# A change to a kernel

A Trainium2 kernel in Tile for eight cores. Each change is traced through the code before it is run; then its result is given, and at the end why.

## The inputs

From the reference program:

~~~python
kernel_name = 'mk_seq_preln_d1_jaxref_r8_923712'
_drawn_inputs = setup_float32
def setup_float32(seed: int=0):
    np.random.seed(seed)
    _w = jnp.asarray
    def _L0_attn_setup():
        import jax, jax.numpy as jnp
        import numpy as np
        D_MODEL = 128
        D_STATE = 16
        D_CONV = 4
        EXPAND = 2
        D_INNER = EXPAND * D_MODEL
        DT_RANK = (D_MODEL + 15) // 16
        BATCH = 2
        SEQLEN = 256
        key = jax.random.key(0)
        ks = jax.random.split(key, 8)
        s = lambda k, shape, scale: jax.random.normal(k, shape, dtype=jnp.float32) * scale
        return {'x': s(ks[0], (BATCH, SEQLEN, D_MODEL), 1.0), 'W_in': s(ks[1], (D_MODEL, 2 * D_INNER), D_MODEL ** (-0.5)), 'conv_w': s(ks[2], (D_INNER, 1, D_CONV), 0.3), 'conv_b': jnp.zeros((D_INNER,), dtype=jnp.float32), 'W_x': s(ks[3], (D_INNER, DT_RANK + 2 * D_STATE), D_INNER ** (-0.5)), 'W_dt': s(ks[4], (DT_RANK, D_INNER), 2.0 * DT_RANK ** (-0.5)), 'b_dt': s(ks[5], (D_INNER,), 0.1), 'A_log': jnp.log(jnp.tile(jnp.arange(1, D_STATE + 1, dtype=jnp.float32), (D_INNER, 1))), 'D': jnp.ones((D_INNER,), dtype=jnp.float32), 'W_out': s(ks[6], (D_INNER, D_MODEL), D_INNER ** (-0.5))}
    _L0_attn_in = _L0_attn_setup()
    def _L0_ffn_setup():
        import jax, jax.numpy as jnp
        import numpy as np
        B, T, C = (4, 256, 128)
        E, FF, TOPK = (8, 256, 2)
        key = jax.random.key(0)
        k1, k2, k3, k4 = jax.random.split(key, 4)
        s_in = 1.0 / np.sqrt(C)
        s_ff = 1.0 / np.sqrt(FF)
        return {'x': jax.random.normal(k1, (B, T, C), dtype=jnp.float32), 'gate_w': jax.random.normal(k2, (E, C), dtype=jnp.float32) * s_in, 'w1': jax.random.normal(k3, (E, FF, C), dtype=jnp.float32) * s_in, 'w2': jax.random.normal(k4, (E, C, FF), dtype=jnp.float32) * s_ff}
    _L0_ffn_in = _L0_ffn_setup()
    _d = {'L0_attn_x': _L0_attn_in['x'], 'L0_attn_W_in': _L0_attn_in['W_in'], 'L0_attn_conv_w': _L0_attn_in['conv_w'], 'L0_attn_conv_b': _L0_attn_in['conv_b'], 'L0_attn_W_x': _L0_attn_in['W_x'], 'L0_attn_W_dt': _L0_attn_in['W_dt'], 'L0_attn_b_dt': _L0_attn_in['b_dt'], 'L0_attn_A_log': _L0_attn_in['A_log'], 'L0_attn_D': _L0_attn_in['D'], 'L0_attn_W_out': _L0_attn_in['W_out'], 'L0_ffn_gate_w': _L0_ffn_in['gate_w'], 'L0_ffn_w1': _L0_ffn_in['w1'], 'L0_ffn_w2': _L0_ffn_in['w2']}
    _x0 = _d['L0_attn_x']
    _d['L0_attn_x'] = jax.random.normal(jax.random.fold_in(jax.random.key(0), 1), (32, 256, 128), dtype=_x0.dtype)
    del _x0
    return _d
def setup_float32(seed=0):
    import zlib
    import numpy as np
    out = dict(_drawn_inputs(seed))
    spreads = {'L0_attn_conv_b': (0.0, 0.1), 'L0_attn_D': (1.0, 0.2)}
    factors = {'L0_attn_b_dt': 3.332}
    for name, (base, spread) in spreads.items():
        noise = np.random.default_rng([zlib.crc32(name.encode()), seed]).standard_normal(out[name].shape)
        drawn = base * np.exp(spread * noise) if base else spread * noise
        out[name] = jnp.asarray(drawn.astype(out[name].dtype))
    for name, factor in factors.items():
        out[name] = (out[name] * factor).astype(out[name].dtype)
    return out
def setup_inputs():
    return {k: jnp.asarray(v).astype(jnp.bfloat16) for k, v in setup_float32(0).items()}
~~~

## The kernel

This version passes the check below.

~~~python
import concourse.bass as bass
import concourse.tile as tile
from concourse import mybir
from contextlib import ExitStack
F32 = mybir.dt.float32
BF = mybir.dt.bfloat16
AF = mybir.ActivationFunctionType
ALU = mybir.AluOpType
ET = mybir.EngineType
PSUM = bass.MemoryType.PSUM
NE = 8
NS = 16
UNITS = [(0, 2), (2, 1), (3, 1)]
def tok(ap, j):
    base = (j // 2) * 256
    return ap[:, base + j % 2:base + 256:2]
def input_shard_spec():
    return {"L0_attn_x": (("core_a", "core_b", "hbm"), None, None)}
def kernel(tc, ins, outs):
    nc = tc.nc
    out = outs[0]
    x_d = ins["L0_attn_x"]
    groups = [list(range(8))]
    nu = len(UNITS)
    with ExitStack() as es:
        cp = es.enter_context(tc.sbuf_pool(name="const", bufs=1))
        hp = es.enter_context(tc.sbuf_pool(name="head", bufs=2))
        wp = es.enter_context(tc.sbuf_pool(name="work", bufs=2))
        dp = es.enter_context(tc.tile_pool(name="dscr", bufs=1, space=bass.MemoryType.DRAM))
        pb = es.enter_context(tc.tile_pool(name="pb", bufs=3, space=PSUM))
        py = es.enter_context(tc.tile_pool(name="py", bufs=2, space=PSUM))
        pm = es.enter_context(tc.tile_pool(name="pm", bufs=3, space=PSUM))
        x_sb = {}
        for u, (s0, ns) in enumerate(UNITS):
            x_sb[u] = cp.tile([128, 2 * ns, 128], BF, name=f"x{u}")
        def load_x(u, eng):
            s0, ns = UNITS[u]
            eng.dma_start(out=x_sb[u][:].rearrange("p (s j) c -> p s (j c)", j=2),
                          in_=x_d[s0:s0 + ns, :, :].rearrange("s (p j) c -> p s (j c)", j=2))
        load_x(0, nc.sync)
        cwr = cp.tile([128, 256, 4], BF, name="cwr")
        nc.scalar.dma_start(out=cwr[:], in_=ins["L0_attn_conv_w"][:, :, :].rearrange("d o k -> (o d k)").partition_broadcast(128).rearrange("p (d k) -> p d k", k=4))
        w_in = cp.tile([128, 512], BF, name="w_in")
        nc.sync.dma_start(out=w_in[:], in_=ins["L0_attn_W_in"][:, :])
        a_log = cp.tile([128, 2, NS], BF, name="a_log")
        nc.scalar.dma_start(out=a_log[:], in_=ins["L0_attn_A_log"][:, :].rearrange("(j p) n -> p j n", p=128))
        smb = cp.tile([6, 128], BF, name="smb")
        for i, k in enumerate(["L0_attn_conv_b", "L0_attn_b_dt", "L0_attn_D"]):
            nc.sync.dma_start(out=smb[2 * i:2 * i + 2, :], in_=ins[k][:].rearrange("(j p) -> j p", p=128))
        w_x = cp.tile([128, 2, 40], BF, name="w_x")
        nc.sync.dma_start(out=w_x[:], in_=ins["L0_attn_W_x"][:, :].rearrange("(j p) n -> p j n", p=128))
        w_dt = cp.tile([8, 256], BF, name="w_dt")
        nc.sync.dma_start(out=w_dt[:], in_=ins["L0_attn_W_dt"][:, :])
        load_x(1, nc.sync)
        load_x(2, nc.sync)
        w_out = cp.tile([128, 2, 128], BF, name="w_out")
        nc.sync.dma_start(out=w_out[:], in_=ins["L0_attn_W_out"][:, :].rearrange("(j p) c -> p j c", p=128))
        gw = cp.tile([8, 128], BF, name="gw")
        nc.sync.dma_start(out=gw[:], in_=ins["L0_ffn_gate_w"][:, :])
        w1 = cp.tile([128, NE, 2, 128], BF, name="w1")
        w2 = cp.tile([128, NE, 256], BF, name="w2")
        ones = cp.tile([128, 128], BF, name="ones")
        nc.vector.memset(ones[:], 1.0)
        ident = cp.tile([128, 128], BF, name="ident")
        nc.gpsimd.affine_select(out=ident[:], in_=ones[:], pattern=[[1, 128]], compare_op=ALU.is_equal,
                                fill=0.0, base=0, channel_multiplier=-1)
        mhalf = cp.tile([128, 4], F32, name="mhalf")
        nc.vector.memset(mhalf[:], -0.5)
        eps = cp.tile([128, 1], F32, name="eps")
        nc.vector.memset(eps[:], 1e-5)
        sm = cp.tile([128, 3, 2], F32, name="sm")
        negA = cp.tile([128, 2, NS], F32, name="negA")
        expA = cp.tile([128, 2, NS], F32, name="expA")
        wk = [cp.tile([128, 4, 128], BF, name=f"wk{i}") for i in range(2)]
        dD = cp.tile([128, 2, 128], BF, name="dD")
        gT = cp.tile([128, 8], BF, name="gT")
        w1T = cp.tile([128, NE, 256], BF, name="w1T")
        w2T = cp.tile([128, NE, 2, 128], BF, name="w2T")
        S = {}
        for u, (s0, ns) in enumerate(UNITS):
            S[u] = dict(ntt=2 * ns, T=256 * ns, ns=ns, s0=s0, G=2 // ns)
        def ln_stats(u, src, tag, on_act):
            ntt = S[u]["ntt"]
            st = wp.tile([128, ntt, 6], F32, name="st", tag="st" + tag)
            mv = wp.tile([128, ntt, 2], F32, name="mv", tag="mv" + tag)
            for j in range(ntt):
                nc.vector.bn_stats(out=st[:, j, :], in_=src[:, j, :])
            for j in range(ntt):
                nc.vector.bn_aggr(out=mv[:, j, :], in_=st[:, j, :])
            rs = wp.tile([128, ntt], F32, name="rstd", tag="rstd" + tag)
            if on_act:
                nc.scalar.activation(out=rs[:], in_=mv[:, :, 1], func=AF.Ln, bias=eps[:])
                nc.scalar.activation(out=rs[:], in_=rs[:], func=AF.Exp, scale=-0.5)
            else:
                nc.vector.tensor_scalar(out=rs[:], in0=mv[:, :, 1], scalar1=1e-5, scalar2=None, op0=ALU.add)
                nc.gpsimd.tensor_tensor(out=rs[:], in0=rs[:], in1=mhalf[:, 0:ntt], op=ALU.pow)
            return mv, rs
        def ln_apply(u, src, dst, mv, rs):
            for j in range(S[u]["ntt"]):
                nc.vector.tensor_scalar(out=dst[:, j, :], in0=src[:, j, :], scalar1=mv[:, j, 0:1],
                                        scalar2=rs[:, j:j + 1], op0=ALU.subtract, op1=ALU.mult)
        def head_a(u):
            d = S[u]
            ntt, ns = d["ntt"], d["ns"]
            mv, rs = ln_stats(u, x_sb[u], "a", u == 0)
            yield
            yield
            xln = hp.tile([128, ntt, 128], BF, name="xln", tag="xln", bufs=1)
            ln_apply(u, x_sb[u], xln, mv, rs)
            yield
            xT = hp.tile([128, ns, 260], BF, name="xT")
            nc.gpsimd.memset(xT[:, :, 0:4], 0.0)
            ps = pm.tile([128, ns, 256], BF, name="ps_t", tag="mm")
            for j in range(ntt):
                nc.tensor.transpose(ps[:, j // 2, (j % 2) * 128:(j % 2) * 128 + 128], xln[:, j, :], ident[:])
            yield
            nc.vector.tensor_copy(xT[:, :, 4:260].rearrange("p s (q j) -> p s j q", j=2), ps[:].rearrange("p s (j q) -> p s j q", j=2))
            d["xT"] = xT
        def head_u(u):
            d = S[u]
            ntt, T, ns, xT = d["ntt"], d["T"], d["ns"], d["xT"]
            uu = d["u"] = hp.tile([128, 2, T], BF, name=f"uu{u}", bufs=1)
            d["rs"] = hp.tile([128, 2, T], BF, name=f"rs{u}", bufs=1)
            for dt in range(2):
                ps = pm.tile([128, T], F32, name="ps_c", tag="mm")
                for k in range(4):
                    nc.tensor.matmul(ps[:].rearrange("p (s t) -> p s t", s=ns), lhsT=wk[dt][:, k, :],
                                     rhs=xT[:, :, 1 + k:257 + k], start=(k == 0), stop=(k == 3))
                nc.scalar.activation(out=uu[:, dt, :], in_=ps[:], func=AF.Silu, bias=sm[:, 0, dt:dt + 1])
                yield
        def head_r(u):
            d = S[u]
            T, ns = d["T"], d["ns"]
            for dt in range(2):
                ps = pm.tile([128, T], F32, name="ps_r", tag="mm")
                nc.tensor.matmul(ps[:].rearrange("p (s t) -> p s t", s=ns), lhsT=w_in[:, 256 + dt * 128:384 + dt * 128],
                                 rhs=d["xT"][:, :, 4:260], start=True, stop=True)
                nc.scalar.activation(out=d["rs"][:, dt, :], in_=ps[:], func=AF.Silu)
                yield
        def head_x(u):
            d = S[u]
            ntt, T, uu = d["ntt"], d["T"], d["u"]
            ps = pm.tile([40, T], F32, name="ps_x", tag="mm")
            for dt in range(2):
                nc.tensor.matmul(ps[:], lhsT=w_x[:, dt, :], rhs=uu[:, dt, :], start=(dt == 0), stop=(dt == 1))
            psb = pm.tile([128, ntt, NS], F32, name="ps_B", tag="mm")
            for j in range(ntt):
                for dt in range(2):
                    nc.tensor.matmul(psb[:, j, :], lhsT=tok(uu[:, dt, :], j), rhs=w_x[:, dt, 8:24],
                                     start=(dt == 0), stop=(dt == 1))
            yield
            dbc = d["dbc"] = hp.tile([40, T], BF, name="dbc")
            nc.vector.tensor_copy(dbc[:], ps[:])
            bt = d["bt"] = hp.tile([128, ntt, NS], BF, name="bt")
            nc.vector.tensor_copy(bt[:], psb[:])
            scr = dp.tile([NS, T], BF, name=f"scr{u}")
            nc.sync.dma_start(out=scr[:], in_=dbc[24:40, :])
            crep = d["crep"] = hp.tile([128, NS, T], BF, name=f"crep{u}", bufs=1)
            for q in range(4):
                nc.sync.dma_start(out=crep[:, 4 * q:4 * q + 4, :], in_=scr[4 * q:4 * q + 4, :].partition_broadcast(128))
            d["diag"] = hp.tile([128, ntt, NS, 128], BF, name=f"diag{u}", bufs=1)
            yield
        def head_d(u):
            d = S[u]
            T, dbc = d["T"], d["dbc"]
            dl = d["dl"] = hp.tile([128, 2, T], BF, name=f"dl{u}", bufs=1)
            for dt in range(2):
                ps = pm.tile([128, T], F32, name="ps_d", tag="mm")
                nc.tensor.matmul(ps[:], lhsT=w_dt[:, dt * 128:(dt + 1) * 128], rhs=dbc[0:8, :], start=True, stop=True)
                nc.scalar.activation(out=dl[:, dt, :], in_=ps[:], func=AF.Softplus, bias=sm[:, 1, dt:dt + 1])
                yield
        def head_e(u):
            d = S[u]
            ntt, T, ns, dl = d["ntt"], d["T"], d["ns"], d["dl"]
            du = hp.tile([128, 2, T], BF, name="du", tag="du", bufs=1)
            duT = d["duT"] = hp.tile([128, ntt, 256], BF, name=f"duT{u}", bufs=1)
            pst = pm.tile([128, ntt, 256], BF, name="ps_t2", tag="mm")
            for dt in range(2):
                nc.vector.tensor_tensor(out=du[:, dt, :], in0=dl[:, dt, :], in1=d["u"][:, dt, :], op=ALU.mult)
                for j in range(ntt):
                    nc.tensor.transpose(pst[:, j, dt * 128:(dt + 1) * 128], tok(du[:, dt, :], j), ident[:])
            for s in range(2):
                if s < ns:
                    nc.vector.memset(dl[:, :, s * 256:s * 256 + 1], 1e30)
            yield
            nc.vector.tensor_copy(duT[:], pst[:])
            d["yg"] = hp.tile([128, 2, T], BF, name="yg")
            yield
        load = dict(v=0.0, p=0.0)
        def diag(u, n0, n1):
            d = S[u]
            for j in range(d["ntt"]):
                nc.gpsimd.affine_select(out=d["diag"][:, j, n0:n1, :], in_=d["bt"][:, j, n0:n1, None].to_broadcast([128, n1 - n0, 128]),
                                        pattern=[[0, n1 - n0], [1, 128]], compare_op=ALU.is_equal, fill=0.0, base=0,
                                        channel_multiplier=-1)
                load["p"] += 0.1 + 0.12 * (n1 - n0)
                yield
        def diag_all(u, step):
            for n0 in range(0, NS, step):
                yield from diag(u, n0, n0 + step)
        STEPS = []
        for u in range(nu):
            for dt in range(2):
                for n in range(0, NS, S[u]["G"]):
                    STEPS.append((u, dt, n))
        NSTEP = len(STEPS)
        first = {u: min(i for i, s in enumerate(STEPS) if s[0] == u) for u in range(nu)}
        at_, bt_, ht_, hct, yt = {}, {}, {}, {}, {}
        eptr = [0]
        def exps_to(g):
            while eptr[0] < min(g, NSTEP) and "dl" in S[STEPS[eptr[0]][0]]:
                u, dt, n = STEPS[eptr[0]]
                d = S[u]
                T, G = d["T"], d["G"]
                a = wp.tile([128, G, T], F32, name="a", tag="a", bufs=16)
                for i in range(G):
                    nc.scalar.activation(out=a[:, i, :], in_=d["dl"][:, dt, :], func=AF.Exp, scale=negA[:, dt, n + i:n + i + 1])
                at_[eptr[0]] = a
                eptr[0] += 1
        def emit_b(g):
            if g >= NSTEP:
                return
            u, dt, n = STEPS[g]
            d = S[u]
            T, G = d["T"], d["G"]
            b = bt_[g] = pb.tile([128, 512], F32, name="b", tag="b")
            for i in range(G):
                for j in range(d["ntt"]):
                    nc.tensor.matmul(tok(b[:, i * T:(i + 1) * T], j), lhsT=d["duT"][:, j, dt * 128:(dt + 1) * 128],
                                     rhs=d["diag"][:, j, n + i, :], start=True, stop=True)
        def emit_scan(g):
            h = ht_[g] = wp.tile([128, 512], BF, name="h", tag="h", bufs=6)
            nc.vector.tensor_tensor_scan(out=h[:], data0=at_.pop(g)[:].rearrange("p g t -> p (g t)"), data1=bt_.pop(g)[:],
                                         initial=0.0, op0=ALU.mult, op1=ALU.add)
            load["v"] += 1.12
        def emit_hc(g):
            u, dt, n = STEPS[g]
            d = S[u]
            hc = hct[g] = wp.tile([128, 512], BF, name="hc", tag="hc", bufs=6)
            if load["p"] + 1.11 <= load["v"] + 1.5:
                eng = nc.gpsimd
                load["p"] += 1.11
            else:
                eng = nc.vector
                load["v"] += 0.34
            eng.tensor_tensor(out=hc[:], in0=ht_.pop(g)[:], in1=d["crep"][:, n:n + d["G"], :].rearrange("p g t -> p (g t)"), op=ALU.mult)
        def emit_y(g):
            u, dt, n = STEPS[g]
            d = S[u]
            T, G = d["T"], d["G"]
            if n == 0:
                yt[(u, dt)] = py.tile([128, T], F32, name="y", tag="y")
            y = yt[(u, dt)]
            hc = hct.pop(g)
            for i in range(G):
                nc.tensor.matmul(y[:], lhsT=ident[:], rhs=hc[:, i * T:(i + 1) * T], start=(n + i == 0), stop=False)
            if n + G == NS:
                nc.tensor.matmul(y[:], lhsT=dD[:, dt, :], rhs=d["u"][:, dt, :], start=False, stop=True)
        def emit_yg(g):
            u, dt, n = STEPS[g]
            d = S[u]
            if n + d["G"] == NS:
                nc.vector.tensor_tensor(out=d["yg"][:, dt, :], in0=yt.pop((u, dt))[:], in1=d["rs"][:, dt, :], op=ALU.mult)
                load["v"] += 0.6
        def tail_a(u):
            d = S[u]
            ntt, T = d["ntt"], d["T"]
            po = pm.tile([128, ntt, 128], F32, name="ps_o", tag="mm")
            for j in range(ntt):
                for dt in range(2):
                    nc.tensor.matmul(po[:, j, :], lhsT=tok(d["yg"][:, dt, :], j), rhs=w_out[:, dt, :],
                                     start=(dt == 0), stop=(dt == 1))
            yield
            x1 = d["x1"] = hp.tile([128, ntt, 128], F32, name="x1")
            nc.vector.tensor_tensor(out=x1[:], in0=po[:], in1=x_sb[u][:], op=ALU.add)
            mv, rs = ln_stats(u, x1, "b", False)
            load["v"] += 1.8
            yield
            yield
            xn = hp.tile([128, ntt, 128], BF, name="xn", tag="xln", bufs=1)
            ln_apply(u, x1, xn, mv, rs)
            load["v"] += 1.0
            yield
            ps = pm.tile([128, T], BF, name="ps_t3", tag="mm")
            for j in range(ntt):
                nc.tensor.transpose(ps[:, j * 128:(j + 1) * 128], xn[:, j, :], ident[:])
            yield
            xnT = d["xnT"] = hp.tile([128, T], BF, name="xnT")
            nc.vector.tensor_copy(xnT[:], ps[:])
            pr = pm.tile([128, ntt, NE], F32, name="ps_g", tag="mm")
            for j in range(ntt):
                nc.tensor.matmul(pr[:, j, :], lhsT=xnT[:, j * 128:(j + 1) * 128], rhs=gT[:], start=True, stop=True)
            yield
            sc = wp.tile([128, ntt, NE], F32, name="sc", tag="sc")
            nc.vector.tensor_copy(sc[:], pr[:])
            mx = wp.tile([128, ntt, 8], F32, name="mx", tag="mx")
            rp = wp.tile([128, ntt, 8], F32, name="rp", tag="rp")
            for j in range(ntt):
                nc.vector.max(out=mx[:, j, :], in_=sc[:, j, :])
            ms = wp.tile([128, ntt], F32, name="ms", tag="ms")
            nc.vector.tensor_tensor(out=ms[:], in0=mx[:, :, 0], in1=mx[:, :, 1], op=ALU.add)
            nc.vector.memset(mx[:, :, 2:8], 3e38)
            ex = wp.tile([128, ntt, NE], F32, name="ex", tag="ex")
            nc.vector.scalar_tensor_tensor(out=ex[:], in0=ms[:, :, None].to_broadcast([128, ntt, NE]), scalar=-0.5, in1=sc[:],
                                           op0=ALU.mult, op1=ALU.add)
            for j in range(ntt):
                nc.vector.match_replace(out=rp[:, j, :], in_to_replace=mx[:, j, :], in_values=sc[:, j, :], imm_value=-3e38)
            nc.vector.tensor_tensor(out=rp[:], in0=rp[:], in1=sc[:], op=ALU.not_equal)
            load["v"] += 2.0
            d.update(ex=ex, rp=rp)
            yield
        def gate(u):
            d = S[u]
            ex, rp = d["ex"], d["rp"]
            cw = d["cw"] = hp.tile([128, d["ntt"], NE], F32, name="cw")
            nc.scalar.activation(out=ex[:], in_=ex[:], func=AF.Tanh)
            yield
            nc.vector.tensor_scalar(out=ex[:], in0=ex[:], scalar1=0.5, scalar2=0.5, op0=ALU.mult, op1=ALU.add)
            nc.vector.tensor_tensor(out=cw[:], in0=ex[:], in1=rp[:], op=ALU.mult)
        def moe(u):
            d = S[u]
            ntt, T = d["ntt"], d["T"]
            acc = py.tile([128, ntt, 128], F32, name="acc", tag="y")
            gt = gate(u)
            next(gt)
            hs, pe, ye = {}, {}, {}
            for e in range(NE + 3):
                if e == 1:
                    for _ in gt:
                        pass
                if 2 <= e < NE + 2:
                    k = e - 2
                    ye[k] = wp.tile([128, ntt, 128], BF, name="ye", tag="ye", bufs=2)
                    nc.vector.tensor_tensor(out=ye[k][:], in0=pe.pop(k)[:], in1=d["cw"][:, :, k:k + 1].to_broadcast([128, ntt, 128]), op=ALU.mult)
                    load["v"] += 0.07 + 0.13 * ntt
                if 1 <= e < NE + 1:
                    k = e - 1
                    pe[k] = pm.tile([128, ntt, 128], F32, name="ps_e", tag="mm")
                    for j in range(ntt):
                        for f in range(2):
                            nc.tensor.matmul(pe[k][:, j, :], lhsT=hs[k][:, f, j * 128:(j + 1) * 128], rhs=w2T[:, k, f, :],
                                             start=(f == 0), stop=(f == 1))
                    hs.pop(k)
                if e < NE:
                    hs[e] = wp.tile([128, 2, T], BF, name="hs", tag="hs", bufs=3)
                    if T == 256:
                        ps = pm.tile([128, 2, T], F32, name="ps_h", tag="mm")
                        for f in range(2):
                            nc.tensor.matmul(ps[:, f, :], lhsT=w1T[:, e, f * 128:(f + 1) * 128], rhs=d["xnT"][:], start=True, stop=True)
                        nc.scalar.activation(out=hs[e][:], in_=ps[:], func=AF.Silu)
                    else:
                        for f in range(2):
                            ps = pm.tile([128, T], F32, name="ps_h", tag="mm")
                            nc.tensor.matmul(ps[:], lhsT=w1T[:, e, f * 128:(f + 1) * 128], rhs=d["xnT"][:], start=True, stop=True)
                            nc.scalar.activation(out=hs[e][:, f, :], in_=ps[:], func=AF.Silu)
                if e >= 3 or (e >= 2 and False):
                    k = e - 3
                    nc.tensor.matmul(acc[:], lhsT=ident[:], rhs=ye.pop(k)[:], start=(k == 0), stop=(k == NE - 1))
                yield
            ob = d["ob"] = hp.tile([128, ntt, 128], BF, name="ob")
            nc.vector.tensor_tensor(out=ob[:], in0=acc[:], in1=d["x1"][:], op=ALU.add)
            load["v"] += 0.6
        def send(u):
            d = S[u]
            ntt, ns, s0 = d["ntt"], d["ns"], d["s0"]
            ev = cp.tile([128, 8, ntt * 128], BF, name=f"ev{u}")
            ob = d["ob"]
            with tc.collective(replica_groups=groups, shared_outs=[ev[:]], sems=1) as cc:
                (rv,) = cc.sems
                cc.remote_dma_broadcast_einops(ev[:], ob[:].rearrange("p j c -> p (j c)"), remote_sem=rv, repeat="R p f -> S p R f")
                cc.wait_inc(rv, 16, acquire=[ev[:]])
            ov = out[:, :, :].rearrange("(r s) l c -> r s l c", r=8)
            for s in range(ns):
                nc.sync.dma_start(out=ov[:, s0 + s, :, :].rearrange("r (p j) c -> p r (j c)", j=2),
                                  in_=ev[:, :, s * 256:(s + 1) * 256])
        def setup_a():
            nc.scalar.preload_act_table_set("natural_log_exp_and_others")
            nc.scalar.activation(out=expA[:], in_=a_log[:], func=AF.Exp)
        def setup_b():
            nc.scalar.preload_act_table(AF.Silu)
            cv = cwr[:].rearrange("p d k -> p k d")
            nc.vector.tensor_tensor(out=wk[0][:], in0=cv[:, :, 0:128], in1=w_in[:, None, 0:128].to_broadcast([128, 4, 128]), op=ALU.mult)
            nc.gpsimd.tensor_tensor(out=wk[1][:], in0=cv[:, :, 128:256], in1=w_in[:, None, 128:256].to_broadcast([128, 4, 128]), op=ALU.mult)
        def setup_s():
            pg = pm.tile([128, 6], BF, name="ps_sm", tag="mm")
            nc.tensor.transpose(pg[:], smb[:], ident[0:6, 0:6])
            nc.vector.tensor_copy(sm[:].rearrange("p i j -> p (i j)"), pg[:])
        def setup_c():
            nc.sync.dma_start(out=w1[:], in_=ins["L0_ffn_w1"][:, :, :].rearrange("e (j p) c -> p e j c", p=128))
            nc.sync.dma_start(out=w2[:], in_=ins["L0_ffn_w2"][:, :, :].rearrange("e c f -> c e f"))
        def setup_w():
            pg = pm.tile([128, 8], BF, name="ps_gt", tag="mm")
            nc.tensor.transpose(pg[:], gw[:], ident[0:8, 0:8])
            nc.scalar.copy(gT[:], pg[:])
            yield
            for q in range(4):
                ps = pm.tile([128, 2, 256], BF, name="ps_w1", tag="mm")
                for i in range(2):
                    for f in range(2):
                        nc.tensor.transpose(ps[:, i, f * 128:(f + 1) * 128], w1[:, 2 * q + i, f, :], ident[:])
                nc.scalar.copy(w1T[:, 2 * q:2 * q + 2, :], ps[:])
                yield
            for q in range(4):
                ps = pm.tile([128, 2, 2, 128], BF, name="ps_w2", tag="mm")
                for i in range(2):
                    for f in range(2):
                        nc.tensor.transpose(ps[:, i, f, :], w2[:, 2 * q + i, f * 128:(f + 1) * 128], ident[:])
                nc.scalar.copy(w2T[:, 2 * q:2 * q + 2, :, :], ps[:])
                yield
        def chain(*gens):
            for gn in gens:
                yield from gn
        def run(gn):
            for _ in gn:
                pass
        def call(fn):
            fn()
            return
            yield
        def mk_burst_heads():
            for u in (1, 2):
                yield from head_a(u)
            yield "burst"
            yield from head_r(0)
            for u in (1, 2):
                yield from head_u(u)
                yield from head_r(u)
            for u in (1, 2):
                yield from head_x(u)
            for u in (1, 2):
                yield from head_d(u)
            yield "end"
            for u in (1, 2):
                yield from head_e(u)
        def mk_moe(u):
            yield from tail_a(u)
            yield "burst"
            yield from moe(u)
            yield "end"
            send(u)
        AHEAD = 13
        LY = 4
        with tc.manual_schedule(engines={ET.Activation, ET.PE, ET.DVE, ET.Pool}):
            setup_a()
            ha = head_a(0)
            next(ha)
            setup_b()
            for _ in ha:
                pass
            setup_s()
            run(head_u(0))
            run(head_x(0))
            setup_c()
            run(diag(0, 0, 2))
            run(head_d(0))
            nc.vector.tensor_scalar(out=negA[:], in0=expA[:], scalar1=-1.0, scalar2=None, op0=ALU.mult)
            for dt in range(2):
                nc.vector.tensor_scalar(out=dD[:, dt, :], in0=ident[:], scalar1=sm[:, 2, dt:dt + 1], scalar2=None, op0=ALU.mult)
            run(head_e(0))
            run(diag(0, 2, 4))
            load.update(v=0.0, p=2.0)
            tasks = []
            pool_bg = chain(*[diag(0, n0, n0 + 4) for n0 in (4, 8, 12)])
            burst = [False]
            emit_b(0)
            emit_b(1)
            pool_q = [pool_bg]
            bh = mk_burst_heads()
            sched = {0: [bh], 20: [setup_w()]}
            for u in range(1, nu):
                sched.setdefault(first[u] + LY + 2, []).append(mk_moe(u - 1))
            rate = {id(bh): 2}
            diag_started = set()
            g = 0
            while g < NSTEP + LY + 2:
                tasks += sched.get(g, [])
                if g < NSTEP and not burst[0]:
                    exps_to(g + AHEAD)
                for t in list(tasks):
                    for _ in range(rate.get(id(t), 1) if burst[0] else 1):
                        r = next(t, "done")
                        if r == "done":
                            tasks.remove(t)
                            break
                        elif r == "burst":
                            burst[0] = True
                            exps_to(g + 15)
                        elif r == "end":
                            burst[0] = False
                for u in (1, 2):
                    if "bt" in S[u] and u not in diag_started:
                        diag_started.add(u)
                        pool_q.append(diag_all(u, 4))
                emit_b(g + 2)
                if g < NSTEP:
                    exps_to(g + 1)
                    emit_scan(g)
                if 0 <= g - 1 < NSTEP:
                    emit_hc(g - 1)
                npc = 2 if g < 6 else 1
                for _ in range(npc):
                    while pool_q:
                        if next(pool_q[0], "done") == "done":
                            pool_q.pop(0)
                        else:
                            break
                if 0 <= g - LY < NSTEP:
                    emit_y(g - LY)
                if 0 <= g - LY - 1 < NSTEP:
                    emit_yg(g - LY - 1)
                g += 1
            for t in tasks:
                run(t)
            run(tail_a(nu - 1))
            run(moe(nu - 1))
            send(nu - 1)
~~~

## The check

Each version is built for the chip and then run in the instruction-level simulator with its race detector on. The run must end, and the outputs must be finite and agree with the reference within bounds. A version can fail by a data race, a semaphore race, a deadlock, NaN or inf, wrong values, a read of memory that it has not written, or a refusal by the build. The simulator fills memory that was never written with NaN and refuses most reads of bytes that still belong to an earlier tile. Tile gives a tile its slot at its first write; tiles of one tag take their slots in the order in which the code first writes them, while other ready work may be reordered; a deadlock over slots is found when the kernel is built. The race detector takes semaphore waits and drains, with what follows from them, as order. Queue order serves between TensorE's matmuls and transposes, except in the row-tile case below; on another engine it does not order a compute instruction's write after an earlier compute instruction's read, whatever the distance. It also counts as data races, when nothing orders them, two engines on one PSUM bank and 32-partition quadrant, reads included; two matmuls from different row tiles of one tiling mode into one bank and quadrant; and two Pool instructions in which different Q7 cores both read or both write the same 16 partitions, the cores being counted from each operand's start partition. A wait on an engine's compute instruction covers its earlier compute instructions. Most reads of SBUF or PSUM bytes last written under another tensor's name are refused, padding included.

## Change 1, to the kernel above

~~~diff
--- before.py
+++ after.py
@@ -10,7 +10,7 @@
 PSUM = bass.MemoryType.PSUM
 NE = 8
 NS = 16
-UNITS = [(0, 2), (2, 1), (3, 1)]
+UNITS = [(0, 1), (1, 2), (3, 1)]
 def tok(ap, j):
     base = (j // 2) * 256
     return ap[:, base + j % 2:base + 256:2]
@@ -76,6 +76,10 @@
         gT = cp.tile([128, 8], BF, name="gT")
         w1T = cp.tile([128, NE, 256], BF, name="w1T")
         w2T = cp.tile([128, NE, 2, 128], BF, name="w2T")
+        def warm(n):
+            ps = pm.tile([128, 128], F32, name="ps_w", tag="mm")
+            for i in range(n):
+                nc.tensor.matmul(ps[:], lhsT=ones[:], rhs=ones[:], start=True, stop=True)
         S = {}
         for u, (s0, ns) in enumerate(UNITS):
             S[u] = dict(ntt=2 * ns, T=256 * ns, ns=ns, s0=s0, G=2 // ns)
@@ -237,7 +241,7 @@
             u, dt, n = STEPS[g]
             d = S[u]
             hc = hct[g] = wp.tile([128, 512], BF, name="hc", tag="hc", bufs=6)
-            if load["p"] + 1.11 <= load["v"] + 1.5:
+            if g < NSTEP - 3 and load["p"] + 1.11 <= load["v"] + 1.5:
                 eng = nc.gpsimd
                 load["p"] += 1.11
             else:
@@ -317,13 +321,33 @@
             yield
             nc.vector.tensor_scalar(out=ex[:], in0=ex[:], scalar1=0.5, scalar2=0.5, op0=ALU.mult, op1=ALU.add)
             nc.vector.tensor_tensor(out=cw[:], in0=ex[:], in1=rp[:], op=ALU.mult)
-        def moe(u):
+        def moe(u, free=False):
             d = S[u]
             ntt, T = d["ntt"], d["T"]
+            ph, th = (pb, "b") if free else (pm, "mm")
             acc = py.tile([128, ntt, 128], F32, name="acc", tag="y")
             gt = gate(u)
             next(gt)
             hs, pe, ye = {}, {}, {}
+            def up(e):
+                hs[e] = wp.tile([128, 2, T], BF, name="hs", tag="hs", bufs=3)
+                if T == 256:
+                    ps = ph.tile([128, 2, T], F32, name="ps_h", tag=th)
+                    for f in range(2):
+                        nc.tensor.matmul(ps[:, f, :], lhsT=w1T[:, e, f * 128:(f + 1) * 128], rhs=d["xnT"][:], start=True, stop=True)
+                    nc.scalar.activation(out=hs[e][:], in_=ps[:], func=AF.Silu)
+                else:
+                    for f in range(2):
+                        ps = ph.tile([128, T], F32, name="ps_h", tag=th)
+                        nc.tensor.matmul(ps[:], lhsT=w1T[:, e, f * 128:(f + 1) * 128], rhs=d["xnT"][:], start=True, stop=True)
+                        nc.scalar.activation(out=hs[e][:, f, :], in_=ps[:], func=AF.Silu)
+            def down(k):
+                pe[k] = pm.tile([128, ntt, 128], F32, name="ps_e", tag="mm")
+                for j in range(ntt):
+                    for f in range(2):
+                        nc.tensor.matmul(pe[k][:, j, :], lhsT=hs[k][:, f, j * 128:(j + 1) * 128], rhs=w2T[:, k, f, :],
+                                         start=(f == 0), stop=(f == 1))
+                hs.pop(k)
             for e in range(NE + 3):
                 if e == 1:
                     for _ in gt:
@@ -333,27 +357,11 @@
                     ye[k] = wp.tile([128, ntt, 128], BF, name="ye", tag="ye", bufs=2)
                     nc.vector.tensor_tensor(out=ye[k][:], in0=pe.pop(k)[:], in1=d["cw"][:, :, k:k + 1].to_broadcast([128, ntt, 128]), op=ALU.mult)
                     load["v"] += 0.07 + 0.13 * ntt
+                if e < NE:
+                    up(e)
                 if 1 <= e < NE + 1:
-                    k = e - 1
-                    pe[k] = pm.tile([128, ntt, 128], F32, name="ps_e", tag="mm")
-                    for j in range(ntt):
-                        for f in range(2):
-                            nc.tensor.matmul(pe[k][:, j, :], lhsT=hs[k][:, f, j * 128:(j + 1) * 128], rhs=w2T[:, k, f, :],
-                                             start=(f == 0), stop=(f == 1))
-                    hs.pop(k)
-                if e < NE:
-                    hs[e] = wp.tile([128, 2, T], BF, name="hs", tag="hs", bufs=3)
-                    if T == 256:
-                        ps = pm.tile([128, 2, T], F32, name="ps_h", tag="mm")
-                        for f in range(2):
-                            nc.tensor.matmul(ps[:, f, :], lhsT=w1T[:, e, f * 128:(f + 1) * 128], rhs=d["xnT"][:], start=True, stop=True)
-                        nc.scalar.activation(out=hs[e][:], in_=ps[:], func=AF.Silu)
-                    else:
-                        for f in range(2):
-                            ps = pm.tile([128, T], F32, name="ps_h", tag="mm")
-                            nc.tensor.matmul(ps[:], lhsT=w1T[:, e, f * 128:(f + 1) * 128], rhs=d["xnT"][:], start=True, stop=True)
-                            nc.scalar.activation(out=hs[e][:, f, :], in_=ps[:], func=AF.Silu)
-                if e >= 3 or (e >= 2 and False):
+                    down(e - 1)
+                if e >= 3:
                     k = e - 3
                     nc.tensor.matmul(acc[:], lhsT=ident[:], rhs=ye.pop(k)[:], start=(k == 0), stop=(k == NE - 1))
                 yield
@@ -435,12 +443,13 @@
         def mk_moe(u):
             yield from tail_a(u)
             yield "burst"
-            yield from moe(u)
+            yield from moe(u, u == nu - 1)
             yield "end"
             send(u)
         AHEAD = 13
         LY = 4
         with tc.manual_schedule(engines={ET.Activation, ET.PE, ET.DVE, ET.Pool}):
+            warm(48)
             setup_a()
             ha = head_a(0)
             next(ha)
@@ -469,7 +478,7 @@
             sched = {0: [bh], 20: [setup_w()]}
             for u in range(1, nu):
                 sched.setdefault(first[u] + LY + 2, []).append(mk_moe(u - 1))
-            rate = {id(bh): 2}
+            rate = {id(bh): 3}
             diag_started = set()
             g = 0
             while g < NSTEP + LY + 2:
@@ -477,7 +486,7 @@
                 if g < NSTEP and not burst[0]:
                     exps_to(g + AHEAD)
                 for t in list(tasks):
-                    for _ in range(rate.get(id(t), 1) if burst[0] else 1):
+                    for _ in range(rate.get(id(t), 1)):
                         r = next(t, "done")
                         if r == "done":
                             tasks.remove(t)
@@ -509,8 +518,8 @@
                 if 0 <= g - LY - 1 < NSTEP:
                     emit_yg(g - LY - 1)
                 g += 1
-            for t in tasks:
-                run(t)
-            run(tail_a(nu - 1))
-            run(moe(nu - 1))
-            send(nu - 1)
+            tasks.append(mk_moe(nu - 1))
+            while tasks:
+                for t in list(tasks):
+                    if next(t, "done") == "done":
+                        tasks.remove(t)
~~~

### Trace

1. Hunks in order.
 - `UNITS` becomes (0,1),(1,2),(3,1). Units 0 and 2 have ntt=2, T=256, G=2; unit 1 has ntt=4, T=512, G=1.
 - `warm` adds a `ps_w` tile of tag "mm" and 48 matmuls on `ones`.
 - `emit_hc` keeps the last three steps off Pool.
 - `moe` gains `free`, puts `ps_h` in `pb` for the last unit, and issues `up(e)` before `down(e-1)`.
 - `mk_moe` passes `u == nu - 1`.
 - `warm(48)` is issued first.
 - The rate of `bh` becomes 3, now outside bursts too.
 - The ending interleaves the remaining tasks with `mk_moe(nu - 1)`.

2. Step list. Unit 0 has 8 steps for each dt, so steps 0..15 with n = 0,2,..,14. Unit 1 has steps 16..47 and unit 2 has 48..63, so NSTEP is 64. `first` is 0, 16, 48. Image rows are still covered: s0=0 (1 row), s0=1 (2 rows), s0=3 (1 row). Tiles named by unit keep the same total bytes, and shared tags keep the same largest size. Space closes.

3. `warm`: does `ones` have a writer? `nc.vector.memset(ones[:], 1.0)` stands before it. The tile is [128,128] F32, 512 B, in one bank, and every matmul has start=True. Nothing reads it, so it is free after its last matmul. Closed.

4. Does the head of unit 1 finish before step 16 is emitted? `emit_b(16)` comes at g=14. At rate 3, resumptions of `bh` 1-9 fall in g=0..2 (the ninth returns "burst"). Resumptions 10-11 are `head_r(0)` and 12 begins `head_u(1)`, all at g=3. 20-23 are `head_x`, at g=6..7; 24-27 are `head_d`, at g=7..8; 28 is "end" at g=9; 29-32 are `head_e`, at g=9..10. So `duT` exists by g=9. The 1e30 memset of dl for unit 1 is issued at resumption 29, and the first exps of step 16 come from `exps_to(23)` at the top of g=10. Order holds.

5. Is there a slot cycle on xT (bufs=2)? The memset of xT2 on Pool at g=2 waits for xT0, last read by `head_r(0)` on TensorE at g=3. DVE's copy into xT2 waits for xT0 too. Between them TensorE has `emit_b(4)`, whose slot was b(1)'s, freed by scan(1) at g=1. `ps_r` takes the third "mm" slot and then that of ps_t1, freed by the copy at g=1. ACT issues only exps 0..15 into 16 slots. TensorE reaches `head_r(0)`, so there is no cycle.

6. PSUM tag "y" (2 slots): acc of unit 0 is first written near g=33, while y(1,0) is live to `emit_yg(31)` at g=36. y(1,1) starts at `emit_y(32)`, also g=36, just before that yg. TensorE waits for DVE's yg, which needs only y(31), issued earlier. DVE's scan(36) needs b(36), issued at g=34. No cycle.

7. diag against `emit_b` for unit 0, since G is now 2. Before the loop, `run(diag(0, 0, 2))` and `run(diag(0, 2, 4))` write n=0..3. `emit_b(0)` reads n=0,1 and `emit_b(1)` reads n=2,3. That matches.

8. First trip, g=0: `emit_b(g + 2)` is `emit_b(2)`. Its step is (0,0,4), and `rhs=d["diag"][:, j, n + i, :]` with i=0,1 reads n=4,5 for j=0,1. Who has written them? `pool_bg` begins with `diag(0, 4, 8)`, a generator whose body runs only when pulled by `next(pool_q[0], "done")`. That pull stands below `emit_b`, `emit_scan` and `emit_hc` in the same trip. With npc=2, j=0 and j=1 of n=4..7 are issued at the end of g=0, after the matmuls. No other call writes diag of unit 0 at n>=4.

9. Could a dependency move the write ahead? Dependencies follow the order in which accesses are traced. The matmul precedes the affine_select, so the edge is write-after-read: Pool waits for the matmul. TensorE and Pool are both in `tc.manual_schedule`, so neither queue is rearranged. The read comes first on every schedule.

10. What do those bytes hold? The tile `diag0` is bufs=1 with its own tag, 2*16*128*2 = 8192 B per partition. Only n=0..3 of each j are written then, so n=4,5 have never been written. They hold the NaN fill.

11. With the old UNITS, G=1 and ntt=4, step 2 read n=2, and n=4 was first read at g=2, after four pulls. The new spacing removes that margin. Later trips: `emit_b(3)` at g=1 reads n=6,7, written at the end of g=0. `emit_b(4)` at g=2 reads n=8,9, pulled at g=1. `emit_b(6)` at g=4 reads n=12,13, pulled at g=2. Only step 2 (dt=0) reads too early.

12. diag of unit 1: pulls begin at g=6 or 7, one for each trip, four for each block of n. `emit_b(16)` at g=14 needs the first block, done by about g=10; n=4 at g=18 needs the second, done by about g=14. Closed.

13. `moe`: in trip e, DVE reads pe(e-2) before `up(e)` allocates, and each `ps_h` has its silu issued before `down(e-1)`, so the three "mm" slots turn over. For unit 2, `ps_h` in `pb` is [128,2,256] F32, 2048 B, one bank, and the scans are over. hs has at most two live of three. w1T and w2T are filled by `setup_w` at g=20..28, ahead of `moe(0)` at about g=30. Closed.

14. Tail: `moe(1)` starts near g=62 and has only its last trips left after g=69, while `mk_moe(2)` is in `tail_a`. po and pe then share "mm"; each reader needs only earlier TensorE work. No cycle.

15. Weighing: no slot cycle was found, so the build should finish. The matmuls of step 2 read n=4,5 of diag0 before any write, on every schedule. The forecast is a refused read of never-written memory; the same fault could instead be reported as the NaN that it carries.

Verdict before the run: it reads memory that it has not written, or goes out of bounds (chance of passing: 4 in 100).

### Result

The version read memory that it had not written, or went out of bounds.

~~~text
concourse.bass_interp.WorkerFailure: Worker process crashed during simulation: 1 (exit code 1), 2 (exit code 1), 3 (exit code 1), 4 (exit code 1), 5 (exit code 1), 6 (exit code 1), 7 (exit code 1), 8 (exit code 1)
Worker 1 raised RuntimeError: Attempt to read data for sbuf tensor diag0_267 (id: 42) accessed memory that's uninitialized
(The other workers' errors are in this exception's `raised`, and on stderr.)
~~~

## Trying a fix

Steps 8 to 11 found this fault. The message's tensor `diag0_267` is `diag0`, read on every worker by `emit_b(2)` at n=4,5 before the first pull of `pool_bg`. The block n=4..7 must be issued before the loop; the later blocks can remain in the background.

~~~diff
--- before.py
+++ after.py
@@ -468,7 +468,8 @@
             run(head_e(0))
             run(diag(0, 2, 4))
+            run(diag(0, 4, 8))
             load.update(v=0.0, p=2.0)
             tasks = []
-            pool_bg = chain(*[diag(0, n0, n0 + 4) for n0 in (4, 8, 12)])
+            pool_bg = chain(*[diag(0, n0, n0 + 4) for n0 in (8, 12)])
             burst = [False]
             emit_b(0)
~~~

`emit_b(2)` and `emit_b(3)` now read a block issued before the loop. The two pulls at g=0 write n=8..11, first read at g=2, and those at g=1 write n=12..15, first read at g=4. No tile is added. The block moves ahead of `load.update`, so some `hc` steps may change engine, with small risk of a new slot cycle. A later fault in the new schedule could still be hidden, but none was found. Chance of passing: 87 in 100.

The patched version passed the check.

The run confirms that the patch cures the fault: with n=4..7 of `diag0` issued before the loop, no unwritten byte is read and the check passes; the patched version was not run on a chip. It gives up the background issue of that one block, whose 2 × 0.58 no longer counts in `load["p"]`, reset to 2.0 afterwards. No other place needs mending.

## Why change 1 failed

The deciding rule, no read before a write, comes from the check and its message; the order comes from the code. A Python generator issues nothing until it is pulled, and Tile cannot add a producer that the code has not yet traced. Before change 1 the same order of lines was safe only because G=1 spread the reads of unit 0 over more steps. A chip would be harmed: step 2 would multiply whatever SBUF held there instead of the diagonal of B.

The trace in hindsight. The forecast was right, by the right cause. Step 8 decided it, and steps 10 and 11 hold on a recount. The failing run got as far as simulation, so the build found no slot deadlock, but it stopped at the read and left later races and values open. The patched version ran to the end and passed, which settles the doubts of steps 5, 6, 13 and 14 for its order of issue, as far as the check sees them. Step 9's write-after-read edge is not seen directly, but the refused read agrees with it.

To carry over. When a change alters how fast a tile filled by a background generator is read or filled, recount for each trip which columns are written before each read, in the order the code issues them.
